# Causal mask for the wide row-maximum units moved from TensorE to VectorE, with a new mask constant and a reordered SP queue

A Trainium2 kernel in raw Bass, reviewed for correctness before it was run.

## The reference

~~~python
import numpy as np
import jax
import jax.numpy as jnp
def _softmax(x, axis=-1):
    return jax.nn.softmax(x, axis=axis)
def _gelu(x):
    return jax.nn.gelu(x, approximate=True)
def _silu(x):
    return jax.nn.silu(x)
def _sigmoid(x):
    return jax.nn.sigmoid(x)
def _layernorm(x, axis=-1, eps=1e-05):
    m = jnp.mean(x, axis=axis, keepdims=True)
    v = jnp.var(x, axis=axis, keepdims=True)
    return (x - m) / jnp.sqrt(v + eps)
def _scatter_add(tgt, idx, src, axis=0):
    return tgt.at[idx].add(src)
def _segment_sum(src, seg, n):
    return jax.ops.segment_sum(src, seg, n)
kernel_name = 'mk_adaln_d1_jaxref_r4_ba4b26'
def setup_inputs(seed: int=0):
    np.random.seed(seed)
    _w = jnp.asarray
    def _L0_attn_setup():
        import jax, jax.numpy as jnp
        import numpy as np
        NUM_HEADS = 16
        key = jax.random.key(seed)
        k1, k2, k3, k4 = jax.random.split(key, 4)
        B, N, D = (4, 512, 256)
        inputs = jax.random.normal(k1, (B, N, D), dtype=jnp.float32)
        w_in = jax.random.normal(k2, (3 * D, D), dtype=jnp.float32) * D ** (-0.5)
        w_out = jax.random.normal(k3, (D, D), dtype=jnp.float32) * D ** (-0.5)
        b_out = jax.random.normal(k4, (D,), dtype=jnp.float32) * 0.02
        return {'inputs': inputs, 'w_in': w_in, 'w_out': w_out, 'b_out': b_out}
    _L0_attn_in = _L0_attn_setup()
    def _L0_ffn_setup():
        import jax, jax.numpy as jnp
        import numpy as np
        DIM = 256
        def _reference_tuple_inner(x, W_r, W_k, W_v, mu_r, mu_k):
            B, T, C = x.shape
            x_prev = jnp.concatenate([jnp.zeros((B, 1, C), x.dtype), x[:, :-1, :]], axis=1)
            xr = mu_r * x + (1.0 - mu_r) * x_prev
            xk = mu_k * x + (1.0 - mu_k) * x_prev
            r = jax.nn.sigmoid(jnp.einsum('btc,dc->btd', xr, W_r))
            k = jnp.einsum('btc,dc->btd', xk, W_k)
            k_act = jnp.square(jax.nn.relu(k))
            out = r * jnp.einsum('btc,dc->btd', k_act, W_v)
            new_state = x[:, -1, :]
            return (out, new_state)
        key = jax.random.key(seed)
        ks = jax.random.split(key, 6)
        B, T, C = (8, 512, DIM)
        x = jax.random.normal(ks[0], (B, T, C), dtype=jnp.float32)
        s = 1.0 / np.sqrt(C)
        W_r = jax.random.uniform(ks[1], (C, C), jnp.float32, -s, s)
        W_k = jax.random.uniform(ks[2], (C, C), jnp.float32, -s, s)
        W_v = jax.random.uniform(ks[3], (C, C), jnp.float32, -s, s)
        mu_r = jax.random.uniform(ks[4], (C,), jnp.float32)
        mu_k = jax.random.uniform(ks[5], (C,), jnp.float32)
        return {'x': x, 'W_r': W_r, 'W_k': W_k, 'W_v': W_v, 'mu_r': mu_r, 'mu_k': mu_k}
    _L0_ffn_in = _L0_ffn_setup()
    _L0_c = _w((lambda *s: np.random.randn(*s).astype(np.float32) * 0.05)(8, 256))
    _L0_wmod = _w((lambda *s: np.random.randn(*s).astype(np.float32) * 0.05)(256, 6 * 256) * 256 ** (-0.5))
    _d = {'L0_attn_inputs': _L0_attn_in['inputs'], 'L0_attn_w_in': _L0_attn_in['w_in'], 'L0_attn_w_out': _L0_attn_in['w_out'], 'L0_attn_b_out': _L0_attn_in['b_out'], 'L0_ffn_W_r': _L0_ffn_in['W_r'], 'L0_ffn_W_k': _L0_ffn_in['W_k'], 'L0_ffn_W_v': _L0_ffn_in['W_v'], 'L0_ffn_mu_r': _L0_ffn_in['mu_r'], 'L0_ffn_mu_k': _L0_ffn_in['mu_k'], 'L0_c': _L0_c, 'L0_wmod': _L0_wmod}
    _x0 = _d['L0_attn_inputs']
    _d['L0_attn_inputs'] = jax.random.normal(jax.random.fold_in(jax.random.key(seed), 1), (8, 1024, 256), dtype=_x0.dtype)
    del _x0
    return _d
def reference(L0_attn_inputs, L0_attn_w_in, L0_attn_w_out, L0_attn_b_out, L0_ffn_W_r, L0_ffn_W_k, L0_ffn_W_v, L0_ffn_mu_r, L0_ffn_mu_k, L0_c, L0_wmod):
    def _L0_attn_ref(inputs, w_in, w_out, b_out):
        import jax, jax.numpy as jnp
        import numpy as np
        NUM_HEADS = 16
        B, N, D = inputs.shape
        H = NUM_HEADS
        Hd = D // H
        qkv = jnp.einsum('bnd,ed->bne', inputs, w_in)
        q, k, v = jnp.split(qkv, 3, axis=-1)
        q = q.reshape(B, N, H, Hd).transpose(0, 2, 1, 3)
        k = k.reshape(B, N, H, Hd).transpose(0, 2, 1, 3)
        v = v.reshape(B, N, H, Hd).transpose(0, 2, 1, 3)
        scores = jnp.einsum('bhqd,bhkd->bhqk', q, k) * Hd ** (-0.5)
        causal = jnp.triu(jnp.ones((N, N), dtype=bool), k=1)
        scores = jnp.where(causal, -jnp.inf, scores)
        attn = jax.nn.softmax(scores, axis=-1)
        out = jnp.einsum('bhqk,bhkd->bhqd', attn, v)
        out = out.transpose(0, 2, 1, 3).reshape(B, N, D)
        return jnp.einsum('bnd,ed->bne', out, w_out) + b_out
    def _L0_ffn_ref(x, W_r, W_k, W_v, mu_r, mu_k):
        import jax, jax.numpy as jnp
        import numpy as np
        DIM = 256
        def _reference_tuple_inner(x, W_r, W_k, W_v, mu_r, mu_k):
            B, T, C = x.shape
            x_prev = jnp.concatenate([jnp.zeros((B, 1, C), x.dtype), x[:, :-1, :]], axis=1)
            xr = mu_r * x + (1.0 - mu_r) * x_prev
            xk = mu_k * x + (1.0 - mu_k) * x_prev
            r = jax.nn.sigmoid(jnp.einsum('btc,dc->btd', xr, W_r))
            k = jnp.einsum('btc,dc->btd', xk, W_k)
            k_act = jnp.square(jax.nn.relu(k))
            out = r * jnp.einsum('btc,dc->btd', k_act, W_v)
            new_state = x[:, -1, :]
            return (out, new_state)
        return _reference_tuple_inner(x, W_r, W_k, W_v, mu_r, mu_k)[0]
    x = L0_attn_inputs
    mod = (_silu(L0_c) @ L0_wmod).reshape(L0_c.shape[0], 6, 1, -1)
    sa, ca, ga, sb, cb, gb = (mod[:, 0], mod[:, 1], mod[:, 2], mod[:, 3], mod[:, 4], mod[:, 5])
    ga = (2 * (ga >= 0) - 1) * jnp.maximum(jnp.abs(ga), 0.25)
    gb = (2 * (gb >= 0) - 1) * jnp.maximum(jnp.abs(gb), 0.25)
    h = _layernorm(x, axis=-1) * (1 + ca) + sa
    x = x + ga * _L0_attn_ref(h, L0_attn_w_in, L0_attn_w_out, L0_attn_b_out)
    h = _layernorm(x, axis=-1) * (1 + cb) + sb
    x = x + gb * _L0_ffn_ref(h, L0_ffn_W_r, L0_ffn_W_k, L0_ffn_W_v, L0_ffn_mu_r, L0_ffn_mu_k)
    return x
_drawn_inputs = setup_inputs
def setup_inputs(seed=0):
    import zlib
    import numpy as np
    out = dict(_drawn_inputs(seed))
    spreads = {}
    factors = {'L0_attn_b_out': 25.454,
     'L0_ffn_W_r': 8.0,
     'L0_ffn_W_k': 3.02,
     'L0_ffn_W_v': 2.769,
     'L0_ffn_mu_r': 8.0,
     'L0_ffn_mu_k': 5.006}
    for name, (base, spread) in spreads.items():
        noise = np.random.default_rng([zlib.crc32(name.encode()), seed]).standard_normal(out[name].shape)
        drawn = base * np.exp(spread * noise) if base else spread * noise
        out[name] = jnp.asarray(drawn.astype(out[name].dtype))
    for name, factor in factors.items():
        out[name] = (out[name] * factor).astype(out[name].dtype)
    return out
~~~

## The kernel before

This version passed the check below.

Parts that the change does not touch are left out, as marked.

~~~python
from contextlib import ExitStack
import concourse.bass as bass
from concourse import mybir
F32 = mybir.dt.float32
F32R = mybir.dt.float32r
BF16 = mybir.dt.bfloat16
I32 = mybir.dt.int32
ALU = mybir.AluOpType
ACT = mybir.ActivationFunctionType
AX_X = mybir.AxisListType.X
P = 128
B, N, D, H = 8, 1024, 256, 16
HD = D // H
KC = D // P
NT = N // P
G = 4
HALF = 512
QT = 256
STEPS = 12
COL_BANKS, ROW_BANKS = 2, 4
EPS = 1e-5
SCALE = float(HD) ** -0.5
MASKED = -3.0e38
Q_PARTS = (0, 0, 1)
K_PARTS = (0, 1, 0)
ROWS = len(Q_PARTS) * HD
MROWS = 2
ROW_TILE = 64
MAX_AT = ROW_TILE - MROWS
SQUARE = 32
FILL = 2 * 2 * len(Q_PARTS) * 16
PLACED = 2 * 16
WHOLE_AT, SPANS_AT = 32, 64
COL_STEPS = [(P * j, HALF, j) for j in range(4)] + [(max(HALF, P * j), N, j) for j in range(NT)]
DIAGONAL = [t for t, (q0, _, j) in enumerate(COL_STEPS) if q0 == P * j]
def bank_heads(width):
    return ((0, 2), (1, 3)) if width <= QT else ((0,), (1,), (2,), (3,))
COL_HEADS = [bank_heads(q1 - q0) for q0, q1, _ in COL_STEPS]
COL_FIRST = [sum(len(n) for n in COL_HEADS[:t]) for t in range(STEPS + 1)]
COLS = COL_FIRST[STEPS]
def row_units():
    units = []
    for i in range(NT):
        spans = [(0, P * (i + 1))] if i < 4 else [(0, HALF), (HALF, P * (i + 1))]
        for second, (k0, k1) in enumerate(spans):
            units += [(i, heads, k0, k1, second) for heads in bank_heads(k1 - k0)]
    return units
ROW_UNITS = row_units()
FIRST_HALF = sum(1 for u in ROW_UNITS if u[0] < 4)
UNITS = len(ROW_UNITS)
PER_STEP = [4, 4, 4, 4, 4, 2, 4, 4, 2, 4, 2, 2]
assert sum(PER_STEP) == UNITS
V_EARLY, V_STEPS, QK_STEPS, T_STEPS = (7, 9), (0, 3), (4, 5, 7, 8), (3, 5, 7, 9)
BACK_UNITS = ("out", "norm", "recept", "key", "value")
BACK_STEPS = dict(zip(BACK_UNITS, (2, 6, 10, 11, 13)))
BACK_END = 16
TAIL_START = (8, 11, 15, 18)
TAIL_TICKS = TAIL_START[-1] + BACK_END - STEPS
W_QK, W_V, W_R, W_K, W_F, W_O = 0, 1024, 1536, 2048, 2560, 3072
W_FIXED, W_ALL = 3072, 3584
def build(nc, x, w_in_t, w_out_t, b_out, w_r_t, w_k_t, w_v_t, mu_r, mu_k, c_t, wmod, out):
# ... lines 62 to 66 left out
    with ExitStack() as ctx:
        def sb(name, shape, dt=F32):
            return ctx.enter_context(nc.sbuf_tensor(name, shape, dt))
        def ps(name, shape, dt=F32):
            return ctx.enter_context(nc.psum_tensor(name, shape, dt))
        def sem(name):
            return ctx.enter_context(nc.semaphore(name))
        passed = {name: sem(f"passed_{name}") for name in ("sp", "pool", "dve")}
        def wait_apart(eng, name, semaphore, value):
            if not (isinstance(value, int) and value <= 0):
                eng.wait_ge(semaphore, value)
                eng.sem_inc(passed[name], 1)
        col_pair = ps("col_ps", [P, COL_BANKS, HALF])
        row_pair_ps = [ps(f"row_ps{i}", [P, 2, HALF]) for i in range(ROW_BANKS // 2)]
        col_ps = [col_pair[:, i, :] for i in range(COL_BANKS)]
        row_ps = [row_pair_ps[i // 2][:, i % 2, :] for i in range(ROW_BANKS)]
        val_ps = ps("val_ps", [P, HALF])
        dense_ps = ps("dense_ps", [P, 2, QT])
        dense_flat = dense_ps[:].rearrange("p a n -> p (a n)")
        w_hi = sb("w_hi", [P, W_ALL], F32R)
        w_lo = sb("w_lo", [P, W_ALL], F32R)
        ident = sb("ident", [P, P])
        mask_ident = sb("mask_ident", [P, 2, P], BF16)
        mask_fill = sb("mask_fill", [P, 2, P], BF16)
        mus = sb("mus", [P, 2, KC])
        neg_half = sb("neg_half", [P, NT])
        mod_t = sb("mod_t", [P, B * 8])
        w_out = sb("w_out", [P, KC, D])
        gates_att = sb("gates_att", [P, 2, D])
        gates_mix = sb("gates_mix", [P, D])
        q_stack = [sb(f"q_stack{i}", [P, 2, G // 2, HALF], F32R) for i in range(2)]
        k_stack = [sb(f"k_stack{i}", [P, 2, G // 2, HALF], F32R) for i in range(2)]
        q_parts = [sb(f"q_part{i}", [P, N], F32R) for i in range(2)]
        k_parts = [sb(f"k_part{i}", [P, N], F32R) for i in range(2)]
        v_ones = sb("v_ones", [P, NT, H, HD, 2])
        weights = sb("weights", [P, 2, G, HALF])
        max_parts = [sb(f"max_parts{i}", [P, P], F32R) for i in range(2)]
        max_rows = [sb(f"max_rows{i}", [SQUARE, P]) for i in range(2)]
        val_out = [sb(f"val_out{i}", [P, HALF]) for i in range(2)]
        att = sb("att", [P, KC, N])
        sums = [sb(f"sums{i}", [P, G * HALF // 32]) for i in range(2)]
        recips = sb("recips", [P, KC, HALF])
        att_n = sb("att_n", [P, KC, N])
        o_hi = sb("o_hi", [P, KC, QT], F32R)
# ... lines 111 to 139 left out
        gate_rows = nc.dram_tensor("gate_rows", (B, 3 * D), F32, kind="Internal").ap()
        recip_rows = [nc.dram_tensor(f"recip_rows{i}", (H, HALF), F32, kind="Internal").ap() for i in range(2)]
# ... lines 142 to 235 left out
        gate_out = att_n[0:B].rearrange("p k n -> p (k n)")[:, 0:3 * D].rearrange("p (a n) -> p a n", a=3)
        def attends(kind):
            return kind in ("start", "second", "mid", "last")
        def fronts(kind):
# ... lines 240 to 274 left out
        def exp_index(b, s, c):
            return b * (COLS * G) + (COLS * s + c)
        def bank_of(position, period, banks):
            if position >= banks:
                return position % banks, banks
# ... lines 280 to 323 left out
        BEFORE = {"start": "first", "second": "start", "mid": "second", "last": "mid", "drain": "last"}
# ... lines 325 to 338 left out
        def _(sp):
# ... lines 340 to 354 left out
            def store_gates():
                sp.wait_ge(gates_done, 1)
                sp.dma_start(gate_rows, gate_out.rearrange("p a n -> p (a n)")).then_inc(gate_stored, 16)
                sp.wait_ge(gate_stored, 16)
            def hold(semaphore, value):
                wait_apart(sp, "sp", semaphore, value)
            def fill_stacks(b, s, half, sides):
# ... lines 362 to 365 left out
                for side in sides:
                    stack, parts, which = ((q_stack, q_parts, Q_PARTS), (k_stack, k_parts, K_PARTS))[side]
                    for r, part in enumerate(which):
                        for odd in range(2):
                            at, lo = ROW_TILE * odd + HD * r, 64 * (s % 2) + 32 * odd
                            sp.dma_start(stack[buf][at:at + HD, half].bitcast(F32),
                                         parts[part][lo:lo + 32, cols].bitcast(F32)
                                         ).then_inc(stack_filled[buf][half], 16)
            def place_max(stack, half):
                for odd in range(2):
                    row = ROW_TILE * odd + MAX_AT
                    sp.dma_start(stack[row:row + MROWS, half].rearrange("p g n -> p (g n)").bitcast(F32),
                                 max_rows[half][8 * MROWS * odd:8 * MROWS * (odd + 1), :]).then_inc(max_placed[half], 16)
            def place_values(b, s, half):
                hold(val_copied, b * (2 * G) + (2 * s + half + 1))
                cols = slice(HALF * half, HALF * (half + 1))
                sp.dma_start(att[64 * (s % 2):64 * (s % 2) + 64, s // 2, cols],
                             val_out[half][0:P:2, :]).then_inc(att_placed[half], 16)
                sp.dma_start(sums[half][32 * s:32 * s + 32, :],
                             val_out[half][1:P:32, :]).then_inc(att_placed[half], 16)
            def spread_recips(b, half):
                hold(recip_done, b * 2 + (half + 1))
                sp.dma_start(recip_rows[half].rearrange("h n -> (h n)").rearrange("(p n) -> p n", p=P),
                             sums[half][:]).then_inc(recip_stored[half], 16)
                hold(recip_stored[half], b * 16 + 16)
                hold(att_done, b * 2 + half)
                for c in range(KC):
                    rows = recip_rows[half][8 * c:8 * c + 1, :]
                    sp.dma_start(recips[:, c, :], bass.AP(tensor=rows.tensor, offset=rows.offset,
                                                          ap=[[HALF, 8], [0, HD], [1, HALF]])
                                 ).then_inc(recip_in[half], 16)
            def load_residual(b, s):
                hold(out_stored[s % 2], (b * 2 + (s // 2 - 2)) * 16)
                sp.dma_start(xq[s % 2][:], x_tiles[b - 1:b, :, 2 * s:2 * s + 2, :]).then_inc(xq_in[s % 2], 16)
            def store_quarter(b, s):
                hold(out_done, quarters(b, s) + 1)
                sp.dma_start(out_tiles[b - 1:b, :, 2 * s:2 * s + 2, :], residual(b, s)).then_inc(out_stored[s % 2], 16)
            def store_tail(s):
                sp.wait_ge(out_done, quarters(B, s) + 1)
                sp.dma_start(out_tiles[B - 1:B, :, 2 * s:2 * s + 2, :], residual(B, s)).then_inc(out_stored_tail, 16)
            def load_gates(b):
                hold(xb_done, b * G)
                sp.dma_start(gates_att[:].rearrange("p a n -> p (a n)"),
                             gate_rows[b:b + 1, 0:2 * D].partition_broadcast(P)).then_inc(gates_att_in, 16)
            def load_mix_gate(b):
                hold(out_done, quarters(b, 0))
                sp.dma_start(gates_mix[:], gate_rows[b - 1:b, 2 * D:3 * D].partition_broadcast(P)
                             ).then_inc(gates_mix_in, 16)
            def body(b, kind):
                for s in range(1 if kind == "drain" else G):
                    if has_rows(kind, s):
                        fill_stacks(b, s + 1, 1, (0,) if kind == "first" else (0, 1))
                        if kind == "first":
                            store_gates()
                    if attends(kind):
                        hold(max_turned, b * (2 * G) + (2 * s + 2))
                        place_max(q_stack[s % 2], 1)
                    if backs(kind) and kind != "drain":
                        load_residual(b, s)
                    if has_late(kind, s):
                        if s == 1:
                            hold(att_done, b * 2)
                        if s == 0:
                            place_values(b - 1, G - 1, 1)
                        else:
                            place_values(b, s - 1, 1)
                    if fronts(kind) and attends(kind) and s == 0:
                        hold(xn_a_done, b * 4 + 4)
                        sp.dma_start(xa[:], x_tiles[bass.ds(b + 1, 1)]).then_inc(xa_in, 16)
                    if attends(kind) and s == G - 1:
                        load_gates(b)
                    if backs(kind) and s == 0:
                        load_mix_gate(b)
                        spread_recips(b - 1, 1)
                    if s == 0 and kind in ("mid", "last", "drain"):
                        store_quarter(b - 1, G - 1)
                    if s > 0 and backs(kind) and kind != "drain":
                        store_quarter(b, s - 1)
                    if attends(kind):
                        if s == 0:
                            hold(att_done, b * 2 - 1)
                        place_values(b, s, 0)
                    if has_rows(kind, s):
                        hold(max_turned, b * (2 * G) + (2 * (s + 1) + 1))
                        place_max(q_stack[(s + 1) % 2], 0)
                    if fronts(kind) if s >= 2 else attends(kind):
                        fill_stacks(b, s + 2, 0, (0,) if kind == "first" and s == 2 else (0, 1))
                    if attends(kind) and s == G - 1:
                        spread_recips(b, 0)
            pipeline(nc.sync, body)
            for s in range(G):
                store_tail(s)
            for i in range(2):
                sp.wait_ge(out_stored[i], 16 * 2 * (B - 1))
            sp.wait_ge(out_stored_tail, 16 * G)
        @block.gpsimd
        def _(pool):
            nc.gpsimd.memset(ident[:], 0.0)
            nc.gpsimd.memset(mask_ident[:], 0.0)
            nc.gpsimd.memset(mask_fill[:], 0.0)
            nc.gpsimd.memset(neg_half[:], -0.5)
            for stack in q_stack:
                nc.gpsimd.memset(stack[:].bitcast(F32), 0.0).then_inc(consts_zero, 1)
            pool.wait_ge(consts_zero, 2)
            nc.gpsimd.affine_select(out=ident[:], in_=ident[:], compare_op=ALU.not_equal, fill=1.0, base=0,
                                    pattern=[[-1, P]], channel_multiplier=1).then_inc(consts_done, 1)
            for odd in range(2):
                pool.wait_ge(consts_done, odd + 1)
                rows = slice(ROW_TILE * odd, ROW_TILE * (odd + 1))
                nc.gpsimd.affine_select(out=mask_ident[rows], in_=mask_ident[rows], compare_op=ALU.not_equal, fill=1.0,
                                        base=0, pattern=[[ROW_TILE, 2], [-1, P]], channel_multiplier=1)
                nc.gpsimd.affine_select(out=mask_fill[rows], in_=mask_fill[rows], compare_op=ALU.is_ge,
                                        fill=MASKED, base=0, pattern=[[ROW_TILE, 2], [-1, P]],
                                        channel_multiplier=1).then_inc(consts_done, 1)
            pool.wait_ge(consts_done, 3)
            def open_first():
                pool.wait_ge(mv_a_done, 4)
                nc.gpsimd.tensor_scalar(var_first, mv_first[:, :, 1], EPS, None, ALU.add).then_inc(var_a_done, 4)
                pool.wait_ge(var_a_done, 4)
                nc.gpsimd.tensor_tensor(rstd_first, var_first, neg_half[:], ALU.pow).then_inc(rstd_a_done, 4)
                pool.wait_ge(rstd_a_done, 4)
                pool.sem_inc(shift_a_done, 4)
                for k in range(4):
                    cols = slice(QT * k, QT * (k + 1))
                    wait_apart(pool, "pool", free["transposed"], k + 1)
                    nc.gpsimd.tensor_tensor(h_lo[:, :, cols], h_first[:, :, cols], h_hi[:, :, cols].bitcast(F32),
                                            ALU.subtract).then_inc(h_lo_done, 1)
                pool.wait_ge(w_done, 1)
                nc.gpsimd.memset(v_ones[:], 1.0).then_inc(ones_done, 1)
                pool.wait_ge(ones_done, 1)
            def rstd(var, mv, out_t, shift, mv_done, var_done, rstd_done, shift_done, xn_done, count):
                wait_apart(pool, "pool", mv_done, count)
                wait(pool, xn_done, count - 1)
                nc.gpsimd.tensor_scalar(shift[:], mv[:, :, 0], -1.0, None, ALU.mult)
                nc.gpsimd.tensor_scalar(var[:], mv[:, :, 1], EPS, None, ALU.add).then_inc(var_done, 1)
                pool.wait_ge(var_done, count)
                nc.gpsimd.tensor_tensor(out_t[:], var[:], neg_half[:, 0:2], ALU.pow).then_inc(rstd_done, 1)
                pool.wait_ge(rstd_done, count)
                nc.gpsimd.tensor_tensor(shift[:], shift[:], out_t[:], ALU.mult).then_inc(shift_done, 1)
            def select(b, s, t):
                c0, c1 = COL_FIRST[t], COL_FIRST[t + 1]
                for part in range(2):
                    wait_apart(pool, "pool", exp_done, exp_index(b, s, c0 + (c1 - c0) // 2 * (part + 1)))
                    heads = slice(2 * part, 2 * part + 2) if c1 - c0 == 4 else slice(part, G, 2)
                    w = weights[:, t % 2, heads, 0:P]
                    nc.gpsimd.affine_select(out=w, in_=w, compare_op=ALU.is_ge, fill=0.0, base=0,
                                            pattern=[[0, 2], [1, P]], channel_multiplier=-1).then_inc(sel_done, 1)
            def front(b, kind, s, t):
                if s == 1 and fronts(kind) and attends(kind) and t + 1 in T_STEPS:
                    k = T_STEPS.index(t + 1)
                    rstd(var_a, mv_a, rstd_a, shift_a, mv_a_done, var_a_done, rstd_a_done, shift_a_done, xn_a_done,
# ... lines 517 to 536 left out
            def back(b, s, u):
# ... lines 538 to 544 left out
                if u == (0 if tail else 2):
                    if not tail:
                        pool.wait_ge(xq_in[s % 2], (b * 2 + (s // 2 - 1)) * 16)
                    gb = gates_att[:, 1:2, :].broadcast_to([P, 2, D])
                    nc.gpsimd.tensor_tensor(xr, xr, gb, ALU.add).then_inc(xb_done, 1)
                if u == 5:
                    rstd(var_c, mv_c, rstd_c, shift_c, mv_c_done, var_c_done, rstd_c_done, shift_c_done, xn_c_done,
# ... lines 552 to 573 left out
            def finish(b, s, u):
# ... lines 575 to 577 left out
                if u == 15:
# ... lines 579 to 583 left out
                    if not tail:
                        pool.wait_ge(scaled_done, q + 1)
                        nc.gpsimd.tensor_tensor(xr, xr, mix_out[:], ALU.add).then_inc(out_done, 1)
            def body(b, kind):
                for s, t, at in timeline(b, kind):
# ... lines 589 to 600 left out
        def _(act):
            act.wait_ge(cond_loaded, 32)
            nc.scalar.activation(c_tanh, c_sb, ACT.Tanh, scale=0.5).then_inc(tanh_done, 1)
            act.wait_ge(w_qk_loaded, 16)
            nc.scalar.activation(w_hi[:, W_QK:W_V], w_raw[:, W_QK:W_V], ACT.Copy).then_inc(w_qk_hi_done, 1)
# ... lines 606 to 635 left out
            def exps(b, s, t, c):
# ... lines 637 to 642 left out
                nc.scalar.activation(weights[:, t % 2, heads[0]:heads[0] + 2 * n, 0:q1 - q0].rearrange(
                    "p (n o) q -> p o n q", o=2), col_pair[:, :, 0:n * (q1 - q0)].rearrange(
                    "p o (n q) -> p o n q", n=n), ACT.Exp, scale=SCALE).then_inc(exp_done, 2)
            def copy_values(b, s, half):
                act.wait_ge(val_done, val_index(b, s, 12 if half else 4))
# ... lines 648 to 687 left out
            def empty_dense(b, s, u):
# ... lines 689 to 697 left out
                if u == 11:
                    act.wait_ge(ready["recept"], q + 1)
                    wait(act, out_done, q - 1 if b == B and s else q)
                    nc.scalar.activation(recept_of(b, s), dense_of(b, s), ACT.Tanh, scale=0.5).then_inc(free["recept"], 1)
                if u == 12:
                    act.wait_ge(ready["key"], q + 1)
# ... lines 704 to 747 left out
        def _(dve):
# ... lines 749 to 753 left out
            dve.wait_ge(tanh_done, 1)
            nc.vector.scalar_tensor_tensor(c_silu, c_tanh, 1.0, c_sb, ALU.add, ALU.mult).then_inc(setup_chain, 1)
            dve.wait_ge(setup_chain, 1)
            nc.vector.tensor_scalar(c_silu, c_silu, 0.5, None, ALU.mult).then_inc(silu_done, 1)
            def open_first():
# ... lines 759 to 780 left out
                for i in (2, 6):
                    last = nc.vector.tensor_scalar(mods[:, :, i:i + 2], mods[:, :, i:i + 2], 1.0, None, ALU.add)
                last.then_inc(setup_done, 1)
                dve.wait_ge(setup_done, 1)
                for k in range(4):
                    dve.wait_ge(h_hi_done, k + 1)
                    dense = row_ps[k][:].rearrange("p (c n) -> p c n", c=KC)
                    for c in range(KC):
                        last = nc.vector.tensor_scalar(h_first[:, c, QT * k:QT * (k + 1)], dense[:, c, :],
                                                       mod_t[:, 2 + c:3 + c], mod_t[:, c:c + 1], ALU.mult, ALU.add)
                    last.then_inc(free["transposed"], 1)
                dve.wait_ge(w_hi_done, 1)
                nc.vector.tensor_tensor(w_lo[:, W_V:W_FIXED], w_raw[:, W_V:W_FIXED],
                                        w_hi[:, W_V:W_FIXED].bitcast(F32), ALU.subtract).then_inc(w_done, 1)
                for half in range(2):
                    cols = slice(HALF * half, HALF * (half + 1))
                    for side in range(2):
                        parts = (q_parts, k_parts)[side]
# ... lines 799 to 803 left out
            def gates():
# ... lines 805 to 807 left out
                nc.vector.tensor_scalar(gate_abs, gate_val, -1.0, None, ALU.mult).then_inc(setup_chain, 1)
                nc.vector.tensor_scalar(gate_sgn, gate_val, 0.0, 2.0, ALU.is_ge, ALU.mult).then_inc(setup_chain, 1)
                dve.wait_ge(setup_chain, 4)
                nc.vector.tensor_tensor(gate_abs, gate_abs, gate_val, ALU.max).then_inc(setup_chain, 1)
                dve.wait_ge(setup_chain, 5)
                nc.vector.tensor_scalar(gate_abs, gate_abs, 0.25, None, ALU.max).then_inc(setup_chain, 1)
                nc.vector.tensor_scalar(gate_sgn, gate_sgn, -1.0, None, ALU.add).then_inc(setup_chain, 1)
                dve.wait_ge(setup_chain, 7)
                nc.vector.tensor_tensor(gate_val, gate_abs, gate_sgn, ALU.mult).then_inc(setup_chain, 1)
                dve.wait_ge(setup_chain, 8)
                dve.wait_ge(small_loaded, 64)
                dve.wait_ge(h_lo_done, 4)
                nc.vector.tensor_copy(gate_out[:, 0, :], gate_val[:, 0:D])
                nc.vector.tensor_tensor(gate_out[:, 1, :], gate_val[:, 0:D], b_rows, ALU.mult)
                nc.vector.tensor_scalar(gate_out[:, 2, :], gate_val[:, D:2 * D], 0.5, None, ALU.mult
                                        ).then_inc(gates_done, 1)
            def maximum(b, s, u):
                at = unit_index(b, s, u)
                banks = row_pair_ps[bank_of(UNITS * ((s + 1) % G) + u, UNITS * G, ROW_BANKS)[0] // 2]
                dve.wait_ge(rows_ready, at + 2)
                i, heads, k0, k1, second = ROW_UNITS[u]
                half, n = i // 4, len(heads)
                apart = 8 if half else 16
                col = (SPANS_AT + 16 * second if half else WHOLE_AT) + 4 * (heads[0] // 2) + i % 4
                dest = max_parts[half][:, col:col + 2 * apart].bitcast(F32).rearrange(
                    "p (o c) -> p o c", o=2)[:, :, 0:4 * n - 3:4]
                nc.vector.reduce_max(dest, banks[:, :, 0:n * (k1 - k0)].rearrange("p o (n k) -> p o n k", n=n), AX_X
                                     ).then_inc(max_done, 2)
                if u == FIRST_HALF - 2:
                    split_max(b, s, 0, at + 2)
                if u == UNITS - 2:
                    split_max(b, s, 1, at + 2)
            def split_max(b, s, half, upto):
                chain = b * (3 * G) + (3 * (s + 1) + half)
                dve.wait_ge(max_done, upto)
                parts = max_parts[half]
                areas = parts[:, 0:SPANS_AT].rearrange("p (n o k c) -> p n o k c", n=2, o=2, k=MROWS)
                whole = areas[:, 1:2, :, 0, :].bitcast(F32).rearrange("p n o c -> p o c n")
                if half:
                    spans = parts[:, SPANS_AT:SPANS_AT + 32].bitcast(F32).rearrange("p (n o c) -> p o c n", n=2, o=2)
                    nc.vector.reduce_max(areas[:, 1, :, 0, :].bitcast(F32), spans, AX_X).then_inc(max_chain, 1)
                    chain = chain + 1
                    dve.wait_ge(max_chain, chain)
                pairs = areas[:, :, :, 0, :].bitcast(F32).rearrange("p n o c -> p o c n")
                with nc.allow_low_precision("each output is one part of two, rounded as a part"):
                    nc.vector.tensor_reduce(areas[:, 0, :, 0, :], whole, AX_X, ALU.max, negate=True).then_inc(max_chain, 1)
                    dve.wait_ge(max_chain, chain + 1)
                    nc.vector.tensor_reduce(areas[:, 0, :, 1, :], pairs, AX_X, ALU.add, negate=True).then_inc(max_split, 1)
                dve.wait_ge(max_split, b * (2 * G) + (2 * (s + 1) + half + 1))
                wait(dve, max_placed[half], (b * G + (s + 1)) * PLACED)
                for q in range(P // SQUARE):
                    cols = slice(SQUARE * q, SQUARE * (q + 1))
                    last = nc.vector.transpose(max_rows[half][:, cols], parts[cols, 0:SQUARE].bitcast(F32))
                last.then_inc(max_turned, 1)
            def layernorm_stats(src, stats, mv, stats_done, mv_done, shift_done, count):
                wait(dve, shift_done, count - 1)
# ... lines 864 to 870 left out
            def front(b, kind, s, t):
                if not (s == 1 and fronts(kind) and attends(kind)):
                    return
                if t + 2 in T_STEPS:
# ... lines 875 to 879 left out
            def rest_of_front(b, kind, s, t):
                unit = front_unit(b, kind, s, t - 1)
                if unit and unit[0] == "transposed":
# ... lines 883 to 886 left out
                    for c in range(KC):
                        last = nc.vector.tensor_scalar(h_full[:, c, :], dense_ps[:, c, :], mod[:, 2 + c:3 + c],
                                                       mod[:, c:c + 1], ALU.mult, ALU.add)
                    last.then_inc(free["transposed"], 1)
                if unit and unit[0] == "qk":
# ... lines 892 to 900 left out
            def empty_dense(b, s, u):
                q = quarters(b, s)
                if u == 3:
                    xr = residual(b, s)
                    dve.wait_ge(xb_done, q + 1)
                    dve.wait_ge(ready["out"], q + 1)
                    nc.vector.tensor_tensor(xr, xr, dense_of(b, s), ALU.add).then_inc(free["out"], 1)
                if u == 14:
                    dve.wait_ge(ready["value"], q + 1)
# ... lines 910 to 924 left out
            def back(b, s, u):
# ... lines 926 to 942 left out
                if tail and u == 15:
                    dve.wait_ge(scaled_done, q + 1)
                    nc.vector.tensor_tensor(xr, xr, recept_of(b, s), ALU.add).then_inc(out_done, 1)
                if u == 4:
                    dve.wait_ge(free["out"], q + 1)
                    layernorm_stats(xr, stats_c, mv_c, stats_c_done, mv_c_done, shift_c_done, q + 1)
            def body(b, kind):
                for s, t, at in timeline(b, kind):
# ... lines 951 to 962 left out
                    front(b, kind, s, t)
                    if t == (6 if kind == "last" else 8) and s == G - 1 and attends(kind):
                        reciprocals(b, 0)
                    if t == (1 if kind == "drain" else 4) and s == 0 and backs(kind):
# ... lines 967 to 970 left out
        def _(pe):
# ... lines 972 to 985 left out
            def stack_at(stack, rows, head, n0, n1):
                half = n0 // HALF
                return stack[rows, half, head // 2, n0 - HALF * half:n1 - HALF * half]
            def score_columns(b, s, t, c):
                q0, q1, j = COL_STEPS[t]
                if c in (0, COL_FIRST[4]):
                    pe.wait_ge(max_placed[t // 4], b * (PLACED * G) + PLACED * (s + 1))
                pair = COL_HEADS[t][c - COL_FIRST[t]:c - COL_FIRST[t] + 2]
                for i in range(len(pair[0])):
                    for odd, heads in enumerate(pair):
                        bank, ago = bank_of(COLS * s + c + odd, COLS * G, COL_BANKS)
                        if i == 0:
                            wait(pe, exp_done, exp_index(b, s, c + odd) + (1 - ago))
                        rows = slice(ROW_TILE * odd, ROW_TILE * (odd + 1))
                        last = nc.tensor.matmul(col_ps[bank][:, i * (q1 - q0):(i + 1) * (q1 - q0)],
                                                stack_at(k_stack[s % 2], rows, heads[i], P * j, P * (j + 1)),
                                                stack_at(q_stack[s % 2], rows, heads[i], q0, q1),
                                                start=(i == 0), stop=(i == len(heads) - 1), skip_group_check=True)
                        if i == len(heads) - 1:
                            last.then_inc(cols_ready, 1)
            def row_bank(b, s, u):
                number, ago = bank_of(UNITS * ((s + 1) % G) + u, UNITS * G, ROW_BANKS)
                wait(pe, max_done, unit_index(b, s, u) + (1 - ago))
                return row_ps[number]
            def row_pair(b, s, u):
                if u in (0, FIRST_HALF):
                    pe.wait_ge(stack_filled[(s + 1) % 2][int(u > 0)], (b * 2 + ((s + 1) // 2 + 1)) * FILL)
                i, _, k0, k1, _ = ROW_UNITS[u]
                pair = (ROW_UNITS[u][1], ROW_UNITS[u + 1][1])
                width = k1 - k0
                stack = (s + 1) % 2
                diagonal = k1 == P * (i + 1)
                banks = [None, None]
                for n in range(len(pair[0])):
                    for odd, heads in enumerate(pair):
                        if n == 0:
                            banks[odd] = row_bank(b, s, u + odd)
                        rows = slice(ROW_TILE * odd, ROW_TILE * odd + MAX_AT)
                        end = n == len(heads) - 1 and not diagonal
                        last = nc.tensor.matmul(banks[odd][:, n * width:(n + 1) * width],
                                                stack_at(q_stack[stack], rows, heads[n], P * i, P * (i + 1)),
                                                stack_at(k_stack[stack], rows, heads[n], k0, k1),
                                                start=(n == 0), stop=end, skip_group_check=True)
                        if end:
                            last.then_inc(rows_ready, 1)
                for n in range(len(pair[0])) if diagonal else ():
                    for a in range(2):
                        for odd in range(2):
                            rows = slice(ROW_TILE * odd, ROW_TILE * (odd + 1))
                            end = n == len(pair[0]) - 1 and a == 1
                            last = nc.tensor.matmul(banks[odd][:, (n + 1) * width - P + ROW_TILE * a:(n + 1) * width],
                                                    mask_ident[rows, a, :], mask_fill[rows, a, ROW_TILE * a:P],
                                                    start=False, stop=end, skip_group_check=True)
                            if end:
                                last.then_inc(rows_ready, 1)
            def values(b, s, t):
                q0, q1, j = COL_STEPS[t]
                base = 0 if t < 4 else HALF
                if t in DIAGONAL:
                    pe.wait_ge(sel_done, b * (16 * G) + (16 * s + 2 * (DIAGONAL.index(t) + 1)))
# ... lines 1046 to 1051 left out
                for h in range(G):
                    last = nc.tensor.matmul(val_ps[32 * h:32 * h + 32, q0 - base:q1 - base],
                                            v_ones[:, j, G * s + h].rearrange("p d a -> p (d a)"),
                                            weights[:, t % 2, h, 0:q1 - q0],
# ... lines 1056 to 1066 left out
            def qk_unit(dense, chunk, k):
                side, half = k % 2, k // 2
                at = D * side + P * chunk
                cols = slice(HALF * half, HALF * (half + 1))
                return product(dense, w(w_hi, W_QK, 512, at, at + P), w(w_lo, W_QK, 512, at, at + P),
                               lambda c: h_hi[:, c, cols], lambda c: h_lo[:, c, cols])
# ... lines 1073 to 1093 left out
                    for c in range(KC):
                        for part in (w_hi, w_lo):
                            nc.tensor.matmul(dense[:, m, :], w(part, at, D, P * m, P * (m + 1))(c), b_hi[:, c, :],
                                             start=(part is w_hi and m == 0 and c == 0), stop=False,
                                             skip_group_check=True)
                pe.wait_ge(b_lo_done, count)
                for m in range(KC):
                    for c in range(KC):
                        last = nc.tensor.matmul(dense[:, m, :], w(w_hi, at, D, P * m, P * (m + 1))(c), b_lo[:, c, :],
                                                start=False, stop=(c == KC - 1), skip_group_check=True)
                return last
            def v_unit(dense, k):
                for i in range(2):
                    cols = slice(P * (2 * k + i), P * (2 * k + i + 1))
                    last = product(dense[:, D * i:D * (i + 1)], lambda c: h_hi[:, c, cols], lambda c: h_lo[:, c, cols],
                                   w(w_hi, W_V, D), w(w_lo, W_V, D))
                return last
            def open_first():
                pe.wait_ge(consts_done, 3)
                for k in range(4):
                    pe.wait_ge(xn_a_done, k + 1)
                    transposes(row_ps[k][:].rearrange("p (c n) -> p c n", c=KC), xn_first[:, 2 * k:2 * k + 2, :]
                               ).then_inc(ready["transposed"], 1)
                gate_sums()
                pe.wait_ge(w_qk_done, 1)
                for k in range(4):
                    pe.wait_ge(h_lo_done, 2 * (k // 2 + 1))
                    wait(pe, free["qk"], k - 1)
                    qk_unit(qk_banks[k % 2], 0, k).then_inc(ready["qk"], 1)
                pe.wait_ge(w_done, 1)
                pe.wait_ge(setup_done, 1)
                for k in range(2):
                    v_unit(v_banks[k], k).then_inc(ready["v"], 1)
                pe.wait_ge(free["v"], 2)
            def front(unit):
                name, k, count = unit
                if name == "v":
# ... lines 1131 to 1139 left out
            def back(b, s, u):
# ... lines 1141 to 1145 left out
                if b == B:
                    if name == "out":
                        pe.wait_ge(max_done, unit_index(B - 1, G - 2, UNITS - 1) + 1)
                    else:
                        before = BACK_UNITS[BACK_UNITS.index(name) - 1]
# ... lines 1151 to 1208 left out
def kernel(**inputs):
# ... lines 1210 to 1228 left out
    args = [nc.dram_tensor(f"in_{n}", a.shape, F32, kind="ExternalInput").ap() for n, a in arrays.items()]
    out = nc.dram_tensor("out", (B, N, D), F32, kind="ExternalOutput").ap()
# ... lines 1231 to 1234 left out
~~~

## The change

The row-score pass finds each query's maximum before the softmax. For the diagonal units that hold one head per bank (384 or 512 columns), the change drops the masking matmuls. VectorE instead adds a precomputed bf16 causal mask and takes the maximum in one `tensor_tensor_reduce` per bank. GpSimd builds the mask once at start-up. On the SP queue, the half-1 `place_max` moves behind transfers that need not wait for the turned maxima, so they are no longer held up behind that wait.

~~~diff
--- before.py
+++ after.py
@@ -87,8 +87,9 @@
         w_lo = sb("w_lo", [P, W_ALL], F32R)
         ident = sb("ident", [P, P])
         mask_ident = sb("mask_ident", [P, 2, P], BF16)
         mask_fill = sb("mask_fill", [P, 2, P], BF16)
+        row_mask = sb("row_mask", [P, HALF], BF16)
         mus = sb("mus", [P, 2, KC])
         neg_half = sb("neg_half", [P, NT])
         mod_t = sb("mod_t", [P, B * 8])
         w_out = sb("w_out", [P, KC, D])
@@ -416,11 +417,8 @@
                     if has_rows(kind, s):
                         fill_stacks(b, s + 1, 1, (0,) if kind == "first" else (0, 1))
                         if kind == "first":
                             store_gates()
-                    if attends(kind):
-                        hold(max_turned, b * (2 * G) + (2 * s + 2))
-                        place_max(q_stack[s % 2], 1)
                     if backs(kind) and kind != "drain":
                         load_residual(b, s)
                     if has_late(kind, s):
                         if s == 1:
@@ -431,8 +429,11 @@
                             place_values(b, s - 1, 1)
                     if fronts(kind) and attends(kind) and s == 0:
                         hold(xn_a_done, b * 4 + 4)
                         sp.dma_start(xa[:], x_tiles[bass.ds(b + 1, 1)]).then_inc(xa_in, 16)
+                    if attends(kind):
+                        hold(max_turned, b * (2 * G) + (2 * s + 2))
+                        place_max(q_stack[s % 2], 1)
                     if attends(kind) and s == G - 1:
                         load_gates(b)
                     if backs(kind) and s == 0:
                         load_mix_gate(b)
@@ -462,8 +463,9 @@
         def _(pool):
             nc.gpsimd.memset(ident[:], 0.0)
             nc.gpsimd.memset(mask_ident[:], 0.0)
             nc.gpsimd.memset(mask_fill[:], 0.0)
+            nc.gpsimd.memset(row_mask[:], 0.0)
             nc.gpsimd.memset(neg_half[:], -0.5)
             for stack in q_stack:
                 nc.gpsimd.memset(stack[:].bitcast(F32), 0.0).then_inc(consts_zero, 1)
             pool.wait_ge(consts_zero, 2)
@@ -477,8 +479,12 @@
                 nc.gpsimd.affine_select(out=mask_fill[rows], in_=mask_fill[rows], compare_op=ALU.is_ge,
                                         fill=MASKED, base=0, pattern=[[ROW_TILE, 2], [-1, P]],
                                         channel_multiplier=1).then_inc(consts_done, 1)
             pool.wait_ge(consts_done, 3)
+            nc.gpsimd.affine_select(out=row_mask[:, HALF - P:HALF], in_=row_mask[:, HALF - P:HALF], compare_op=ALU.is_ge,
+                                    fill=MASKED, base=0, pattern=[[-1, P]], channel_multiplier=1
+                                    ).then_inc(consts_done, 1)
+            pool.wait_ge(consts_done, 4)
             def open_first():
                 pool.wait_ge(mv_a_done, 4)
                 nc.gpsimd.tensor_scalar(var_first, mv_first[:, :, 1], EPS, None, ALU.add).then_inc(var_a_done, 4)
                 pool.wait_ge(var_a_done, 4)
@@ -830,10 +836,18 @@
                 apart = 8 if half else 16
                 col = (SPANS_AT + 16 * second if half else WHOLE_AT) + 4 * (heads[0] // 2) + i % 4
                 dest = max_parts[half][:, col:col + 2 * apart].bitcast(F32).rearrange(
                     "p (o c) -> p o c", o=2)[:, :, 0:4 * n - 3:4]
-                nc.vector.reduce_max(dest, banks[:, :, 0:n * (k1 - k0)].rearrange("p o (n k) -> p o n k", n=n), AX_X
-                                     ).then_inc(max_done, 2)
+                if k1 == P * (i + 1) and n == 1:
+                    for o in range(2):
+                        scores = banks[:, o, 0:k1 - k0]
+                        last = nc.vector.tensor_tensor_reduce(
+                            out=scores, in0=scores, in1=row_mask[:, HALF - (k1 - k0):HALF], scale=1.0, scalar=MASKED,
+                            op0=ALU.add, op1=ALU.max, accum_out=dest[:, o, :])
+                else:
+                    last = nc.vector.reduce_max(dest, banks[:, :, 0:n * (k1 - k0)].rearrange(
+                        "p o (n k) -> p o n k", n=n), AX_X)
+                last.then_inc(max_done, 2)
                 if u == FIRST_HALF - 2:
                     split_max(b, s, 0, at + 2)
                 if u == UNITS - 2:
                     split_max(b, s, 1, at + 2)
@@ -1013,9 +1027,9 @@
                 i, _, k0, k1, _ = ROW_UNITS[u]
                 pair = (ROW_UNITS[u][1], ROW_UNITS[u + 1][1])
                 width = k1 - k0
                 stack = (s + 1) % 2
-                diagonal = k1 == P * (i + 1)
+                diagonal = k1 == P * (i + 1) and len(pair[0]) == 2
                 banks = [None, None]
                 for n in range(len(pair[0])):
                     for odd, heads in enumerate(pair):
                         if n == 0:
@@ -1108,9 +1122,9 @@
                     last = product(dense[:, D * i:D * (i + 1)], lambda c: h_hi[:, c, cols], lambda c: h_lo[:, c, cols],
                                    w(w_hi, W_V, D), w(w_lo, W_V, D))
                 return last
             def open_first():
-                pe.wait_ge(consts_done, 3)
+                pe.wait_ge(consts_done, 4)
                 for k in range(4):
                     pe.wait_ge(xn_a_done, k + 1)
                     transposes(row_ps[k][:].rearrange("p (c n) -> p c n", c=KC), xn_first[:, 2 * k:2 * k + 2, :]
                                ).then_inc(ready["transposed"], 1)
~~~

## The check

The check is the build for the chip, then a run in the instruction-level simulator with its race detector on. The run must end, and the outputs must be finite and agree with the reference within bounds. The ways it can end:

A. it passes
B. a data race: two accesses to the same memory (SBUF, PSUM or DRAM) that nothing orders, a PSUM bank conflict among them
C. a semaphore race: a wait that different increments can meet, or an increment or clear that is not ordered with a wait and can change what the wait sees
D. deadlock or hang: instructions wait on each other for ever, whether the build finds the cycle, the simulator stops, or the run times out
E. NaN or inf turns up in an output or on the way
F. wrong values: finite, but they differ from the reference by more than the check allows
G. a read of memory that was never written or still holds another tile's data, or an access out of bounds
H. the build refuses the kernel: no space, an operand or instruction that the hardware rules do not allow, or a check of the builder such as low-precision accumulation
I. the chip stops the program with an error

## The review, before the run

**Which units change.** `bank_heads` gives one head per bank when the width exceeds 256. The diagonal single-head units are therefore i=2 and i=6 (384 columns) and i=3 and i=7 (512 columns). PE now uses `k1 == P * (i + 1) and len(pair[0]) == 2`. VectorE uses `k1 == P * (i + 1) and n == 1`. The two tests are complementary, so every diagonal unit is masked exactly once. The off-diagonal span (0, 512) of i≥4 matches neither test.

**Semaphore counts.** With `diagonal` false, `end` is true on the score matmul, so each bank still gives one `rows_ready`. The matmul now also carries `stop=True`. `last.then_inc(max_done, 2)` follows the second reduction and keeps two per pair. Bank reuse waits for unit index − 3 or − 2, and that pair's count reaches index − 2, so both banks are free. The first reduction has no increment. It precedes the second on the same in-order engine, a pattern already used by `last.then_inc(free["transposed"], 1)`.

**PSUM.** VectorE now writes the row bank as well as reading it. It starts after `dve.wait_ge(rows_ready, at + 2)`, and PE returns only after `max_done`. The next score matmul has `start=(n == 0)`, so the masked values left behind are overwritten. Only one tensor operand is in PSUM and the write is fp32, which the Trainium skill's PSUM page allows.

**Mask contents.** `row_mask` is zeroed in full. Its last 128 columns keep p − c ≥ 0 and are otherwise filled with −3.0e38, so keys after the query are masked. `row_mask[:, HALF - (k1 - k0):HALF]` is columns 128:512 for width 384 and 0:512 for width 512. The triangle lands on the diagonal block in both cases.

**Mask ordering.** The memset precedes the `consts_zero` increments that GpSimd waits for. The select raises `consts_done` to 4. PE waits for 4 before any row-score matmul, and VectorE reads the mask only after `rows_ready`. The order to VectorE is transitive and complete.

**Output indexing.** For n=1, `0:4 * n - 3:4` leaves `dest` as [P, 2, 1], and `dest[:, o, :]` is [P, 1] fp32. Bank o holds head `heads[0]` + o, as before. `split_max` still waits for `max_done`.

**Numerics.** −3.0e38 is finite in bf16, and a score plus it stays finite in fp32. The diagonal element is never masked, so the maximum is a real score. The seed `MASKED` cannot win.

**SP reorder, races.** `place_max` only moves later. Its consumer is PE at t=4, through `max_placed[1]`.
- `load_residual` keeps its `out_stored` wait.
- The late `place_values` keeps `val_copied`, and at s=1 `att_done`.
- The `xa` load keeps `xn_a_done`.

None of these visibly leaned on `max_turned`.

**SP reorder, deadlock.** This ordering deserves the least trust. The late values of step s−1 must be copied before PE reaches t=4 of step s. `val_ps` is one bank and `weights` has two slots, so that copy must come within the first steps.

At s=1, `hold(att_done, b * 2)` now stands before `place_max`. If the hidden VectorE multiply ran at s=1, t≥5, the queues would lock. Its reciprocals are made at s=0, t=4. The drain makes them at tick 1, and its quarter 2 projects about four ticks later. That spacing puts the multiply before t=5 of s=1.

**Build.** `row_mask` adds 1 KiB per partition. The visible tensors come to roughly 145 KiB and the hidden declarations are not countable, so an overflow of the roughly 208 KiB usable remains possible. Acceptance of `tensor_tensor_reduce` with a PSUM output in place, a bf16 second input and a max reduction rests on the builder. No operand rule shown forbids it.

Chances: A 0.74, B 0.04, C 0.02, D 0.06, E 0.01, F 0.04, G 0.01, H 0.07, I 0.01.

Forecast: A.

## The result

The version passed the check. It also gave the right result on a Trainium2 chip.

## An earlier try

An earlier version of this change failed with a data race:

~~~text
RaceCondition: Serialization hazard (Pool instruction with Q7 core 0 reading SBUF partitions 64-79 then Pool instruction with Q7 core 4 reading SBUF partitions 64-79): the earlier instruction is Pool instruction #17 and engine Pool is only synchronized with Pool instructions through #15 when the current instruction issues; two Q7 cores both reading, or both writing, the same 16 SBUF partitions at the same time can corrupt data and hang the Pool engine (seen on trn2 hardware). Make the Pool engine wait for the earlier instruction's completion before it issues the current one.
Earlier instruction:
I-2017 :  PL TensorScalarAffineSelect out=[dt.bfloat16@mask_fill_set+16384:[[256, 64], [1, 256]]] in=[R[Pool_val_-10374682_2018], dt.bfloat16@mask_fill_set+16384:[[256, 64], [1, 256]]] base=0 pattern=[[64, 2], [-1, 128]] channel_multiplier=1 compare_op=AluOpType.is_ge fill_value=nan  update:S[consts_done]++1
Current instruction:
[cut]
~~~

From that version to this one:

~~~diff
--- before.py
+++ after.py
@@ -473,18 +473,19 @@
                                     pattern=[[-1, P]], channel_multiplier=1).then_inc(consts_done, 1)
             for odd in range(2):
                 pool.wait_ge(consts_done, odd + 1)
                 rows = slice(ROW_TILE * odd, ROW_TILE * (odd + 1))
                 nc.gpsimd.affine_select(out=mask_ident[rows], in_=mask_ident[rows], compare_op=ALU.not_equal, fill=1.0,
                                         base=0, pattern=[[ROW_TILE, 2], [-1, P]], channel_multiplier=1)
                 nc.gpsimd.affine_select(out=mask_fill[rows], in_=mask_fill[rows], compare_op=ALU.is_ge,
                                         fill=MASKED, base=0, pattern=[[ROW_TILE, 2], [-1, P]],
                                         channel_multiplier=1).then_inc(consts_done, 1)
+            pool.wait_ge(consts_done, 3)
             nc.gpsimd.affine_select(out=row_mask[:, HALF - P:HALF], in_=row_mask[:, HALF - P:HALF], compare_op=ALU.is_ge,
                                     fill=MASKED, base=0, pattern=[[-1, P]], channel_multiplier=1
                                     ).then_inc(consts_done, 1)
             pool.wait_ge(consts_done, 4)
             def open_first():
                 pool.wait_ge(mv_a_done, 4)
                 nc.gpsimd.tensor_scalar(var_first, mv_first[:, :, 1], EPS, None, ALU.add).then_inc(var_a_done, 4)
                 pool.wait_ge(var_a_done, 4)
                 nc.gpsimd.tensor_tensor(rstd_first, var_first, neg_half[:], ALU.pow).then_inc(rstd_a_done, 4)
~~~

## Which parts matter

Each of these was run through the same check:

- the change without its part at lines 481 to 481 (from `def open_first():`) of the kernel before: deadlocked ("DeadlockException: Deadlock detected! / simulate(): machine quiescent with 28 timeline(s) still parked — deadlock: /   core 0 I-11538: parked on SemWait { wait: SyncWait { sync_type: semaphore, id: 112, ant_name: Some("consts_done"), wait_mode: sem_ge_imm, wait_value: Some(4), wait_reg: None }, receive_overhead_ns: 12 }")
- the change without its part at lines 834 to 835 (from `nc.vector.reduce_max(dest, banks[:, :, 0:n * (k1 - k0)].rearrange("p o`) of the kernel before: passed the check
- the change without its part at lines 1017 to 1112 (from `diagonal = k1 == P * (i + 1)`) of the kernel before: passed the check

## Why

**GpSimd order for the new constant.** This place decided an earlier try. That try ran the `row_mask` select straight after the loop over `odd`, with no wait between, and failed with a serialization hazard.

The earlier instruction in the message writes `mask_fill_set+16384` in rows of 256 elements. 16384 / 256 = 64, so it is the `odd` = 1 select, which starts at partition 64. There Q7 core 0 reads partitions 64-79. The later instruction, whose text is cut, reads the same partitions with core 4. A select over all 128 partitions from 0 does that.

The two selects touch different tensors. The clash is between cores on the same partitions, so comparing tensors does not reveal it. The only repair between the two versions is `pool.wait_ge(consts_done, 3)` before the new select. The count is right: `ident` gives 1 and the loop gives 2.

**The fourth increment.** In code order, GpSimd raises `consts_done` to 1 (`ident`), to 2 and 3 (the loop), then to 4 (the `row_mask` select). PE's `pe.wait_ge(consts_done, 4)` comes later, in its `open_first`. With the select and its wait left out, GpSimd stops at 3, nothing else shown increments the semaphore, and PE waits for ever. The run shows exactly that: a wait for 4 on `consts_done`, with the machine quiescent.

**Mask written before VectorE reads it.** PE's wait for 4 is one path. It is not the only one. The version without both PE edits waits for 3 and still passes. GpSimd itself waits for 4 before `open_first`. It then increments `h_lo_done`, for which PE waits in `pe.wait_ge(h_lo_done, 2 * (k // 2 + 1))`. VectorE also has `dve.wait_ge(h_lo_done, 4)`.

**Counts on the row banks.** Eight pairs of units for each `b` and `s` (i = 2, 3, 6, 7, two pairs each) take the new path. PE raises `rows_ready` once per bank, from the score matmul when `diagonal` is false. `last.then_inc(max_done, 2)` is on the second reduction. VectorE runs in order, so the first has finished too, and PE's wait in `row_bank` covers both banks. An increment of 2 on each reduction would release banks early (not run).

**In-place write to PSUM.** The masked scores go back into the bank in fp32. The next score matmul there has `start=(n == 0)`, so nothing masked leaks into later sums.

**How much the mask matters.** The runs show less need for it than the code suggests. Without VectorE's masking, the wide diagonal units are masked nowhere, and the check still passes. The row maximum is only a shift that cancels in the softmax. Future keys are removed from the weights by the select with `fill=0.0`. A maximum taken over up to 127 more keys is at least as large, and that did no harm on these inputs.

With the PE edits left out, both engines mask. −3.0e38 twice exceeds the fp32 range, so masked scores would become −inf in PSUM. A maximum ignores them, and that run passes too.

**What is not settled.** A pass does not by itself show that the slice `HALF - (k1 - k0):HALF` puts the triangle in the right place, since leaving the wide diagonal units unmasked also passes. The arithmetic says it does. A mask that covers real keys was not run. No run leaves out the SP reorder on its own. The full version neither deadlocks nor races, but the lines that set the order of `val_copied` and `att_done` are partly left out.

## On a chip

The simulator pass alone leaves open how the hardware treats an in-place PSUM reduction, but a right result on a Trainium2 chip is reported for this version. That result is a weak test of the masked values, since the simulator run without VectorE's masking also passes. The Trainium skill's PSUM page allows what the code does: a 4-byte VectorE write, and one tensor input from PSUM. Nothing shown covers speed or repeated runs on the chip.

## The review in hindsight

The forecast of A was right. What it counted holds in the code: complementary tests on PE and VectorE, one `rows_ready` per bank, two `max_done` per pair, and a fourth `consts_done` for the new wait.

There are real gaps. Under "Mask ordering" the review said "The order to VectorE is transitive and complete", which holds. It never asked what orders the new GpSimd select against the GpSimd select before it. The answer, `pool.wait_ge(consts_done, 3)`, stood in the diff as a context line. Without it the earlier try failed with a race. The start partitions show the danger: 64 in one select, 0 in the next.

The numerics paragraph also did not ask how far the result depends on the mask. It did not note that the maximum only shifts the softmax, or that `fill=0.0` in `select` enforces causality. Noting both would have made the pass without VectorE's masking likely and supported a lower chance for F.

The doubt about the SP order was reasonable. It rested on lines left out above, and the run showed no deadlock.

## What to carry to other kernels

When a GpSimd instruction is added next to others, compare start partitions and not only tensors: two Q7 cores that both read, or both write, the same partitions at the same time can clash even on different tensors, so check that GpSimd waits for the earlier instruction's completion before it issues the later one. When a wait's value is raised, count every increment that must reach it; here one missing increment stopped the whole machine. Before trusting a passing check on a mask or a maximum, ask whether the result depends on it: here the row maximum was taken without the wide units' mask and the check still passed.
